# A change to a kernel

A Trainium2 kernel in raw Bass. Each change is traced through the code before it is run; then its result is given, and at the end why.

## The inputs

From the reference program:

~~~python
kernel_name = 'mk_seq_preln_d1_jaxref_r8_f1b352'
~~~

The reference program's inputs, by name, type and shape:

~~~text
L0_attn_x: float32 [8, 512, 128]
L0_attn_g: float32 [1]
L0_attn_uv_w: float32 [640, 128]
L0_attn_gamma: float32 [2, 128]
L0_attn_beta: float32 [2, 128]
L0_attn_w_rel: float32 [255]
L0_attn_o_w: float32 [128, 256]
L0_attn_res_scale: float32 [128]
L0_ffn_gamma: float32 [128]
L0_ffn_beta: float32 [128]
L0_ffn_Wr: float32 [128, 8]
L0_ffn_br: float32 [8]
L0_ffn_W1: float32 [8, 128, 512]
L0_ffn_b1: float32 [8, 512]
L0_ffn_W2: float32 [8, 512, 128]
L0_ffn_b2: float32 [8, 128]
~~~

## The kernel

This version passes the check below. Parts that the changes do not touch are left out, as marked.

~~~python
import concourse.bass as bass
from concourse import mybir
from contextlib import ExitStack
BATCH, L, D, S, E = 8, 512, 128, 128, 256
NE, F, TOPK = 8, 512, 2
P = 128
T = L // P
NT = BATCH * T
ROWS = BATCH * L
REGION = ROWS + P
SLOTS = NE * REGION + P
NSLOT = 16
FIRST, OLD = 5, 6
NA = FIRST * L * TOPK // P - (NE - 1)
NB1 = (OLD * L * TOPK - NA * P + NE * (P - 1)) // P
NB2 = ((OLD + 1) * L * TOPK - NA * P + NE * (P - 1)) // P
LV = 3
NBLK = ROWS * TOPK // P + NE - 1
NB = NBLK - NA
RW = D + 2
NOWHERE = ROWS * TOPK + 808
EPS = 1e-5
POOL_A, POOL0, ROPE, SOFT, TOP, POS = 9, 22, 4, 10, 3, 6
SEG_AT = 8
TABA, TAIL_AT, TABB = 16, 2, 22
HALF = S // 2
PARTS = ((0, 0), (0, 1), (1, 0))
MID_AT, XN_AT, ROUTER_AT, EXP_AT, PREFIX_AT, COUNT_AT = 2, 3, 5, 7, 8, 10
SCATTER_AT, TAILS_AT, ADD_AT, RES_AT = 11, 29, 61, 4
WROW = F + D + T
def build_layer(nc, x, g, uv_w, gamma, beta, w_rel, o_w, res_scale, ffn_gamma, ffn_beta,
                Wr, br, W1, b1, W2, b2, rope_cos, rope_sin, out):
    f32, f32r, u32, i32 = mybir.dt.float32, mybir.dt.float32r, mybir.dt.uint32, mybir.dt.int32
    ALU = mybir.AluOpType
    ACT = mybir.ActivationFunctionType
    AX = mybir.AxisListType.X
    slots = nc.dram_tensor("slots", [SLOTS, RW], f32).ap()
    y2 = nc.dram_tensor("y2", [ROWS * TOPK, D], f32).ap()
    w_long = nc.dram_tensor("w_long", [1, 3 * P], f32).ap()
    NREL = w_rel.shape[1]
    ctx = ExitStack()
    with ctx:
        def sb(name, shape, dt=f32):
            return ctx.enter_context(nc.sbuf_tensor(name, shape, dt))
        def sem(name):
            return ctx.enter_context(nc.semaphore(name))
        def ps(name, shape):
            return ctx.enter_context(nc.psum_tensor(name, shape, f32))
        B_xT, B_m = ps("B_xT", [P, 512]), ps("B_m", [P, 512])
        B_uv, B_S, B_o = ps("B_uv", [P, 1024]), ps("B_S", [P, 2, 512]), ps("B_o", [P, 1024])
        B_T = (B_xT[:, 0:P], B_S[:, 0, 0:P])
        B_h = (B_uv[:, 0:F], B_uv[:, F:2 * F])
        B_y = (B_o[:, 0:D], B_o[:, 512:512 + D])
        ident = sb("ident", [P, P])
        flip = sb("flip", [P, P])
        ones = sb("ones", [P, P])
        before = sb("before", [P, P])
# ... lines 58 to 70 left out
        G = sb("G", [P, 2, 2 * P], f32r)
# ... lines 72 to 74 left out
        g_col = sb("g_col", [P, 1])
        cosT = sb("cosT", [P, L])
        sinT = sb("sinT", [P, L])
        res_rep = sb("res_rep", [P, D])
# ... lines 79 to 82 left out
        W1s = sb("W1s", [P, NE, WROW])
        W2s = sb("W2s", [P, NE * F])
        b1_rows = sb("b1_rows", [NE * T, P])
        b1_min = sb("b1_min", [P, NE * T])
        c_rows = sb("c_rows", [2 * NE + 1, D])
# ... lines 88 to 109 left out
        base2 = sb("base2", [P, L])
        gbase = sb("gbase", [P, 2, L])
        t1 = sb("t1", [P, 2, L])
        w_row = th_u[0:1, 0:3 * P]
        t2 = sb("t2", [P, 2, L])
# ... lines 115 to 117 left out
        K = sb("K", [P, T, L])
# ... lines 119 to 156 left out
        seg_off = sb("seg_off", [P, LV * NE + 1])
        seg_step = sb("seg_step", [P, LV * NE])
        tail_pos = sb("tail_pos", [P, NE], i32)
        ge_a = th_u[:, 0:NA * NE].rearrange("p (n e) -> p n e", n=NA)
        gen_a = th_v[:, 0:NA * NE].rearrange("p (n e) -> p n e", n=NA)
        ge_b = th_u[:, 0:NB * LV * NE].rearrange("p (n e) -> p n e", n=NB)
        gen_b = th_v[:, 0:NB * LV * NE].rearrange("p (n e) -> p n e", n=NB)
        blk_e = sb("blk_e", [P, max(NA, NB)])
        blk_s = sb("blk_s", [P, max(NA, NB)])
        blk_r = sb("blk_r", [P, max(NA, NB)])
        row_tab = sb("row_tab", [P, NBLK], i32)
        w_tab = sb("w_tab", [P, NBLK], i32)
        d_tab = sb("d_tab", [P, NBLK], i32)
        xb = sb("xb", [P, NSLOT, RW])
        xbT = sb("xbT", [P, 2, P])
        hT = K[:, 0:2, :]
        W1c = [b[:, :, :].rearrange("p k l -> p (k l)")[:, 0:WROW] for b in (t1, t2, qk, s_rel)]
        yd = sb("yd", [P, 2, D])
        yb = u2[:, :, :].rearrange("p q l -> p (q l)").rearrange("p (n d) -> p n d", n=NSLOT)
        fin = [x_all[:, b * T * TOPK:(b + 1) * T * TOPK, :].rearrange("p (t k) d -> p t k d", k=TOPK) for b in range(4)]
        fin += [w.rearrange("p k l -> p (k l)").rearrange("p (t k d) -> p t k d", t=T, k=TOPK)
                for w in (gbase[:, :, :], th_v[:, :].rearrange("p (k l) -> p k l", k=2))]
        fin += [v2[:, q, :, :].rearrange("p t (k d) -> p t k d", k=TOPK) for q in range(2)]
        s_dve0, s_act0 = sem("setup_dve_step"), sem("table_loaded")
        s_ld_uvw, s_ld_b1, s_ld_small, s_ld_skew = sem("uvw_loaded"), sem("b1_loaded"), sem("small_loaded"), sem("skew_loaded")
        s_w_row, s_ld_rope, s_ld_rep, s_ld_w1 = sem("bias_row_filled"), sem("rope_loaded"), sem("rep_loaded"), sem("w1_loaded")
        s_ld_w2, s_ld_b2 = sem("w2_loaded"), sem("b2_loaded")
        s_ld_g, s_ld_affine, s_ld_last = sem("g_loaded"), sem("ffn_affine_loaded"), sem("last_bias_loaded")
        s_pool0 = sem("pool_constants")
        s_wT_ps, s_wT = sem("weights_transposed_psum"), sem("weights_transposed")
        s_b1_ps, s_b1 = sem("b1T_ps"), sem("b1T_step")
        s_c_ps, s_c_rows, s_d_ps, s_d = sem("c_rows_ps"), sem("c_rows_ready"), sem("d_ps"), sem("d_ready")
        x_loaded = sem("x_loaded")
        ln1_step, ln1_var, ln1_rstd = sem("ln1_step"), sem("ln1_var"), sem("ln1_rstd")
        mr1_ready, rg_ready, xs_ready, z_ready, res_step = sem("mr1_ready"), sem("rg_ready"), sem("xs_ready"), sem("z_ready"), sem("res_step")
        xT_ps, xT_ready, xT_split = sem("xT_ps"), sem("xT_ready"), sem("xT_split")
        proj_ps, silu_done = sem("proj_ps"), sem("silu_done")
        scaled, rope_step = sem("base_scaled"), sem("rope_step")
        s_ps, k_step = sem("scores_ps"), sem("k_step")
        av_ps, gated, ow_ps, x1_ready = sem("av_ps"), sem("gated"), sem("ow_ps"), sem("x1_ready")
        ln2_step, ln2_var, ln2_rstd = sem("ln2_step"), sem("ln2_var"), sem("ln2_rstd")
        sc2_ready, xs2_ready, acc_ready = sem("sc2_ready"), sem("xs2_ready"), sem("acc_ready")
        xn_copied = (sem("xn_copied_even"), sem("xn_copied_odd"))
        xnT_ps, xnT_ready, logit_ps = sem("xnT_ps"), sem("xnT_ready"), sem("logit_ps")
        soft_step, exp_done = sem("softmax_step"), sem("exp_done")
        top_step, prefix_ps, pos_step = sem("top_step"), sem("prefix_ps"), sem("pos_step")
        scattered = (sem("scattered_even"), sem("scattered_odd"))
        cnt_ps, tabA_step, tabB_step = sem("count_ps"), sem("tableA_step"), sem("tableB_step")
        seg_known = sem("segments_step")
        dump_zeroed, tails = sem("dump_zeroed"), sem("tails_zeroed")
        blk_loaded = [sem(f"blk_loaded{n}") for n in range(NSLOT)]
        blk_stored = [sem(f"blk_stored{n}") for n in range(NSLOT)]
        xbT_ps, xbT_ready = sem("xbT_ps"), sem("xbT_ready")
# ... lines 210 to 219 left out
        def after(eng, s, value):
            if not isinstance(value, int) or value > 0:
                eng.wait_ge(s, value)
        def tok(b):
            return bass.ds(b * T, T)
        def apart(eng):
            eng.sem_inc(takes_wait[eng.engine], 1)
        def pipeline(eng):
            def at(t):
                return [b if 0 <= b < BATCH else None for b in (t + 2, t + 1, t, t - 1)] + [t]
            for t in range(1, BATCH):
                yield at(t)
        def loads_of(n):
            return 16 * (n // NSLOT + 1)
        def puts_below(k, end):
            return 16 * len(range(k, end, NSLOT))
        def y2_rows(b):
            return y2[b * L * TOPK:(b + 1) * L * TOPK, :].rearrange("(t p k) d -> p t (k d)", p=P, k=TOPK)
        def out_rows(b):
            return out[b, :, :].rearrange("(t p) d -> p t d", p=P)
        def zero_tails(eng, experts):
            for e in experts:
                row = eng.value_load(tail_pos[0:1, e:e + 1], min_val=0, max_val=SLOTS - 2 * P)
                eng.dma_start(slots[bass.ds(row, P), :], zrow[:, :]).then_inc(tails, 16)
        @block.sync
        def _(sp):
            def load_x(b):
                if b > 0:
                    sp.wait_ge(x_loaded, 16 * b)
                sp.dma_start(x_all[:, b * T:(b + 1) * T, :],
                             x[b, :, :].rearrange("(t p) d -> p t d", p=P)).then_inc(x_loaded, 16)
            load_x(0)
            sp.dma_start(uvw_raw[:, :, :], uv_w.rearrange("(c p) d -> p c d", p=P)).then_inc(s_ld_uvw, 16)
            with nc.allow_non_contiguous_dma(reason="128 words each, once"):
                sp.dma_start(g_col[:, :], g.partition_broadcast(P)).then_inc(s_ld_g, 16)
                sp.dma_start(b1_rows[:, :], b1.rearrange("e (c p) -> (e c) p", p=P)).then_inc(s_ld_b1, 16)
                load_x(1)
                sp.dma_start(cosT[:, :], rope_cos).then_inc(s_ld_rope, 16)
                for lo, hi in ((0, HALF), (HALF, 0)):
                    sp.dma_start(sinT[lo:lo + HALF, :], rope_sin[hi:hi + HALF, :]).then_inc(s_ld_rope, 16)
                sp.dma_start(W2s[:, :].rearrange("p (e c d) -> p e c d", e=NE, c=T),
                             W2.rearrange("e (c p) d -> p e c d", p=P)).then_inc(s_ld_w2, 16)
                for rep, vector in ((res_rep, res_scale), (br_rep, br)):
                    sp.dma_start(rep[:, :], vector.partition_broadcast(P)).then_inc(s_ld_rep, 16)
                load_x(2)
                sp.dma_start(wr_sb[:, :], Wr).then_inc(s_ld_affine, 16)
                sp.dma_start(fg_col[:, :], ffn_gamma.rearrange("(d a) -> d a", a=1)).then_inc(s_ld_affine, 16)
                sp.dma_start(fb_col[:, :], ffn_beta.rearrange("(d a) -> d a", a=1)).then_inc(s_ld_affine, 16)
            sp.dma_start(c_rows[NE + 1:2 * NE + 1, :], b2).then_inc(s_ld_b2, 16)
            sp.dma_start(W1s[:, :, 0:F],
                         W1.rearrange("e h f -> h e f")).then_inc(s_ld_w1, 16)
            for b in range(3, BATCH):
                load_x(b)
            sp.wait_ge(s_pool0, POOL0)
            sp.dma_start(slots[NE * REGION:SLOTS, :], zrow[:, :]).then_inc(dump_zeroed, 16)
            def copy_rows(b):
                sp.wait_ge(xs2_ready, b + 1)
                after(sp, scattered[b % 2], 16 * TOPK * T * (b // 2))
                sp.dma_start(rows[:, b % 2, 1, :, 0:D], rows[:, b % 2, 0, :, 0:D]).then_inc(xn_copied[b % 2], 16)
            for b in range(BATCH - 1):
                copy_rows(b)
            def load_block(n):
                k = n % NSLOT
                row = sp.value_load(row_tab[0:1, n:n + 1], min_val=0, max_val=SLOTS - P)
                sp.dma_start(xb[:, k, :], slots[bass.ds(row, P), :]).then_inc(blk_loaded[k], 16)
            sp.wait_ge(tabA_step, TABA)
            sp.wait_ge(scattered[0], 16 * TOPK * T * ((FIRST + 1) // 2))
            sp.wait_ge(scattered[1], 16 * TOPK * T * (FIRST // 2))
# ... lines 288 to 316 left out
            def last_load(eng, t):
                eng.dma_start(fin[BATCH - 1][:, t].rearrange("p k d -> p (k d)"),
                              y2_rows(BATCH - 1)[:, t, :]).then_inc(late_loaded[t], 16)
            def last_store(eng, t):
                eng.wait_ge(late_step, 2 * t + 2)
                eng.dma_start(out_rows(BATCH - 1)[:, t, :], acc[:, (BATCH - 1) * T + t, :]).then_inc(stored, 16)
# ... lines 323 to 332 left out
        def _(pool):
            pool.memset(ones[:, :], 1.0).then_inc(s_pool0, 1)
            pool.memset(ident[:, :], 0.0).then_inc(s_pool0, 1)
            pool.memset(eye8[:, :, :], 0.0).then_inc(s_pool0, 1)
            pool.memset(flip[:, :], 0.0).then_inc(s_pool0, 1)
            pool.memset(minus_half[:, :], -0.5).then_inc(s_pool0, 1)
            pool.wait_ge(s_pool0, 5)
            pool.affine_select(out=ident[:, :], in_=ident[:, :], compare_op=ALU.not_equal, fill=1.0,
                               base=0, pattern=[[-1, P]], channel_multiplier=1).then_inc(s_pool0, 1)
            pool.affine_select(out=before[:, :], in_=ones[:, :], compare_op=ALU.is_gt, fill=0.0,
# ... lines 343 to 347 left out
            def later_constants():
                pool.memset(upto[:, :, :], 1.0).then_inc(s_pool0, 1)
                pool.memset(zrow[:, :], 0.0).then_inc(s_pool0, 1)
                pool.memset(own[:, :, :], 0.0).then_inc(s_pool0, 1)
                pool.memset(taken[:, 0:1], 0.0).then_inc(s_pool0, 1)
                pool.iota(iota8[:, :], [[1, NE]], 0, 0, allow_small_or_imprecise_dtypes=True).then_inc(s_pool0, 1)
                pool.iota(region8[:, :], [[REGION, NE]], 0, 0, allow_small_or_imprecise_dtypes=True).then_inc(s_pool0, 1)
                pool.iota(blk_id[:, :], [[1, NBLK]], 0, 0, allow_small_or_imprecise_dtypes=True).then_inc(s_pool0, 1)
                pool.iota(blk128[:, :], [[P, NBLK]], 0, 0, allow_small_or_imprecise_dtypes=True).then_inc(s_pool0, 1)
                pool.iota(dest[:, :, :], [[1, TOPK], [TOPK * P, T]], 0, TOPK,
                          allow_small_or_imprecise_dtypes=True).then_inc(s_pool0, 1)
                pool.wait_ge(s_pool0, POOL_A + 9)
                pool.affine_select(out=upto[:, :, :], in_=upto[:, :, :], compare_op=ALU.is_ge, fill=0.0,
                                   base=0, pattern=[[1, LV * NE], [-1, LV * NE]], channel_multiplier=0).then_inc(s_pool0, 1)
                pool.affine_select(out=own[:, :, :], in_=own[:, :, :], compare_op=ALU.not_equal, fill=1.0,
                                   base=0, pattern=[[-1, NE], [0, P]], channel_multiplier=1).then_inc(s_pool0, 1)
                pool.wait_ge(s_pool0, POOL_A + 11)
                pool.affine_select(out=own[:, :, :], in_=own[:, :, :], compare_op=ALU.is_gt, fill=1.0,
                                   base=NE, pattern=[[0, NE], [0, P]], channel_multiplier=-1).then_inc(s_pool0, 1)
                pool.memset(zrow[:, D:D + 1].bitcast(u32), NOWHERE).then_inc(s_pool0, 1)
                pool.wait_ge(s_pool0, POOL0)
            def ln1_pow(b):
                pool.wait_ge(ln1_var, b + 1)
                after(pool, z_ready, b)
                pool.tensor_tensor(rs1[:, :, :], pw1[:, :, :],
                                   minus_half[:, :].rearrange("p (a t) -> p a t", a=2),
                                   ALU.pow).then_inc(ln1_rstd, 1)
            def residual(b, q):
                pool.wait_ge(z_ready, b + 1)
                pool.tensor_tensor(z[:, q % 2], z[:, q % 2], res_rep[:, :].unsqueeze(1).broadcast_to([P, T, D]),
                                   ALU.mult).then_inc(res_step, 1)
                pool.wait_ge(res_step, 2 * b + 1)
                after(pool, x1_ready, b)
                pool.tensor_tensor(res[:, :, :], z[:, q % 2], x_all[:, tok(b), :], ALU.add).then_inc(res_step, 1)
            def ln2_pow(b):
                pool.wait_ge(ln2_var, b + 1)
                pool.tensor_tensor(rs2[:, :, :], pw2[:, :, :],
                                   minus_half[:, :].rearrange("p (a t) -> p a t", a=2),
                                   ALU.pow).then_inc(ln2_rstd, 1)
            def scatter_tile(b, q, c):
                if c == 0:
                    pool.wait_ge(pos_step, POS * (b + 1))
                    pool.wait_ge(soft_step, SOFT * (b + 1))
                    pool.wait_ge(xn_copied[b % 2], 16 * (b // 2 + 1))
                pool.indirect_dma_start(
                    out=slots, out_offset=bass.IndirectOffsetOnAxis(ap=pos[:, q % 2, c:c + 1], axis=0),
                    in_=rows[:, q % 2, c // T, c % T, :], in_offset=None).then_inc(scattered[b % 2], 16)
            def scatter(b, q):
                for c in range(TOPK * T):
                    scatter_tile(b, q, c)
            ln1_pow(0)
            later_constants()
            ln1_pow(1)
            pool.wait_ge(s_ld_rep, 16 * 2)
            ln1_pow(2)
            residual(0, 0)
            for n, p, a, r, q in pipeline(pool):
                if a is not None and n is not None:
                    residual(a, q)
                if r is not None:
                    ln2_pow(r)
                if n is not None:
                    ln1_pow(n)
                if r is not None and r > 0 and n is not None:
                    scatter(r - 1, q)
                if a == BATCH - 2:
                    residual(a, q)
                    scatter(r - 1, q)
                if a == BATCH - 1:
                    scatter(r - 1, q)
            ln2_pow(BATCH - 1)
            scatter(BATCH - 2, BATCH - 2)
            def put(n):
                k = n % NSLOT
                pool.wait_ge(y_ready, n + 1)
                pool.indirect_dma_start(
                    out=y2, out_offset=bass.IndirectOffsetOnAxis(ap=xb[:, k, D:D + 1].bitcast(u32), axis=0),
                    in_=yb[:, k, :], in_offset=None, bounds_check=ROWS * TOPK - 1,
                    oob_is_err=False).then_inc(blk_stored[k], 16)
# ... lines 427 to 431 left out
        def _(act):
# ... lines 433 to 442 left out
            act.wait_ge(s_ld_skew, 32)
            act.dma_start(w_skew[:, :], bass.AP(tensor=w_long.tensor, offset=0,
                                                ap=[[1, P], [1, 2 * P]])).then_inc(s_ld_skew, 16)
            def evac_xT(b, q):
                act.wait_ge(xT_ps, b + 1)
                after(act, proj_ps, 3 * b - 3)
                nc.scalar.activation(xT[:, q % 2, 0, :], B_xT[:, :], ACT.Copy).then_inc(xT_ready, 1)
            def silu(b, n, q):
                act.wait_ge(proj_ps, 3 * b + n + 1)
                if n == 0:
                    after(act, scaled, 2 * b)
                if n == 1:
                    after(act, gated, b - 1)
# ... lines 456 to 460 left out
            def evac_xnT(b):
                act.wait_ge(xnT_ps, b + 1)
                after(act, logit_ps, b)
                after(act, s_ld_affine, 0 if b else 48)
                nc.scalar.activation(xnT[:, :], B_m[:, :], ACT.Identity, bias=fb_col[:, :],
                                     scale=fg_col[:, :]).then_inc(xnT_ready, 1)
            def exps(b):
                act.wait_ge(soft_step, SOFT * b + 3)
                nc.scalar.activation(th[:, :, :], lm[:, :, :], ACT.Tanh, scale=0.5).then_inc(exp_done, 1)
            def tile_affine(outs, ins, scale, bias, each=None):
                for t in range(T):
                    last = nc.scalar.activation(outs(t), ins(t), ACT.Identity, bias=bias[:, t:t + 1],
                                                scale=scale[:, t:t + 1])
                    if each is not None and t < T - 1:
                        last.then_inc(each, 1)
                return last
            def scaled_x(b):
                act.wait_ge(rg_ready, 2 * b + 2)
                after(act, xT_ps, b)
                apart(act)
                tile_affine(lambda t: xs[:, t, :], lambda t: x_all[:, bass.ds(b * T + t, 1), :].rearrange("p a d -> p (a d)"),
                            rg, mrg, xs_ready).then_inc(xs_ready, 1)
            def first_norm(b, q):
                act.wait_ge(mr1_ready, b + 1)
                after(act, res_step, 2 * b - 2)
                apart(act)
                tile_affine(lambda t: z[:, q % 2, t, :], lambda t: x_all[:, bass.ds(b * T + t, 1), :].rearrange("p a d -> p (a d)"),
                            rs1[:, 0, :], mr1).then_inc(z_ready, 1)
            def squares(b, j):
                act.wait_ge(s_ps, 4 * b + j + 1)
                after(act, k_step, 8 * b + 2 * j - 2)
                after(act, s_ld_last, 0 if b else 16)
                nc.scalar.activation(s_rel[:, j % 2, :], B_S[:, j % 2, :], ACT.Relu, bias=w_last[:, :]).then_inc(k_step, 1)
                if j == 0:
                    after(act, av_ps, b)
                act.wait_ge(k_step, 8 * b + 2 * j + 1)
                nc.scalar.activation(K[:, j, :], s_rel[:, j % 2, :], ACT.Square).then_inc(k_step, 1)
            def scale_base(b):
                after(act, s_ld_small, 0 if b else 32)
                act.wait_ge(silu_done, 3 * b + 1)
                after(act, rope_step, ROPE * b - 1)
                for k in range(2):
                    nc.scalar.activation(gbase[:, k, :], base2[:, :], ACT.Identity, bias=gb[:, 1, k:k + 1],
                                         scale=gb[:, 0, k:k + 1]).then_inc(scaled, 1)
            def residual_of_ffn(i):
                act.wait_ge(sc2_ready, i // T + 1)
                act.wait_ge(xs2_ready, i // T + 1)
                nc.scalar.activation(acc[:, i, :], acc[:, i, :], ACT.Identity, bias=mr2[:, i:i + 1],
                                     scale=sc2[:, i:i + 1]).then_inc(acc_ready, 1)
            def evac_d(h):
                act.wait_ge(s_d_ps, h + 1)
                nc.scalar.activation(d_b1[:, 4 * h:4 * h + 4, 0:D], B_m[:, :].rearrange("p (e d) -> p e d", d=D),
                                     ACT.Copy).then_inc(s_d, 1)
            def weights_of(n):
# ... lines 515 to 523 left out
            def block_input(n):
                act.wait_ge(xbT_ps, n + 1)
                after(act, h_ps, n - 1)
                nc.scalar.activation(xbT[:, n % 2, :], B_T[n % 2], ACT.Identity, bias=fb_col[:, :],
                                     scale=fg_col[:, :]).then_inc(xbT_ready, 1)
            def weighted(n):
                act.wait_ge(yd_ready, n + 1)
                nc.scalar.activation(yb[:, n % NSLOT, :], yd[:, n % 2, :], ACT.Copy,
                                     scale=xb[:, n % NSLOT, D + 1:D + 2]).then_inc(y_ready, 1)
# ... lines 533 to 578 left out
                if n is not None:
                    silu(n, 0, q)
            for n in range(NBLK + 2):
                if n + 2 < NBLK:
                    weights_of(n + 2)
                if n >= 2:
                    weighted(n - 2)
                if n + 2 < NBLK:
                    block_input(n + 2)
                if n == XN_AT:
                    evac_xnT(BATCH - 1)
                if n % 2 == 0 and RES_AT <= n < RES_AT + 2 * NT:
                    residual_of_ffn((n - RES_AT) // 2)
                if n == EXP_AT:
                    exps(BATCH - 1)
            for k in range(NSLOT):
                act.wait_ge(blk_stored[k], puts_below(k, NBLK))
            for t in (1, 3):
                act.dma_start(fin[BATCH - 1][:, t].rearrange("p k d -> p (k d)"),
                              y2_rows(BATCH - 1)[:, t, :]).then_inc(late_loaded[t], 16)
            for t in (1, 3):
                act.wait_ge(late_step, 2 * t + 2)
                act.dma_start(out_rows(BATCH - 1)[:, t, :], acc[:, (BATCH - 1) * T + t, :]).then_inc(stored, 16)
        @block.tensor
        def _(te):
            te.wait_ge(s_pool0, POOL_A)
            te.wait_ge(s_ld_uvw, 32)
            for c in range(4):
                last = nc.tensor.transpose(B_uv[:, c * P:(c + 1) * P], uvw_raw[:, c, :], ident[:, :])
            nc.tensor.transpose(B_uv[:, 4 * P:5 * P], uvw_raw[:, 4, :], ident[:, :])
            for c in range(2):
                last = nc.tensor.transpose(B_uv[:, 640 + c * P:768 + c * P], ow_raw[:, c * P:(c + 1) * P], ident[:, :])
            last.then_inc(s_wT_ps, 1)
            te.wait_ge(s_ld_b1, 16)
            nc.tensor.transpose(B_m[:, 0:NE * T], b1_rows[:, :], ident[0:NE * T, 0:NE * T]).then_inc(s_b1_ps, 1)
            def bias_window():
                te.wait_ge(s_ld_skew, 48)
                for s in range(2):
                    d = 1 - s
                    last = nc.tensor.matmul(B_o[:, s * P:(s + 1) * P], w_skew[:, d * P:(d + 1) * P], flip[:, :],
                                            start=True, stop=True)
                last.then_inc(s_wT_ps, 1)
            def constant_rows(experts):
                if 0 in experts:
                    te.wait_ge(s_b1, 4)
                    te.wait_ge(s_ld_w2, 16)
                for e in experts:
                    for c in range(T):
                        i = e * T + c
                        last = nc.tensor.matmul(B_m[0:NE + 1, P:2 * P], b1_cols[:, i, :], W2s[:, i * D:(i + 1) * D],
                                                start=(i == 0), stop=(i == NE * T - 1))
                if NE - 1 in experts:
                    last.then_inc(s_c_ps, 1)
            def constants_of(h):
                if h == 0:
                    te.wait_ge(s_c_rows, 1)
                    te.wait_ge(s_pool0, POOL0)
                    te.wait_ge(s_ld_b2, 16)
                after(te, s_d, h)
                for i in range(4):
                    last = nc.tensor.matmul(B_m[:, i * D:(i + 1) * D], own[:, 4 * h + i, :], c_rows[:, :],
                                            start=True, stop=True)
                last.then_inc(s_d_ps, 1)
            def transpose_x(b):
                after(te, silu_done, 3 * b - 2)
                for t in range(T):
                    te.wait_ge(xs_ready, T * b + t + 1)
                    last = nc.tensor.transpose(B_xT[:, t * P:(t + 1) * P], xs[:, t, :], ident[:, :])
                last.then_inc(xT_ps, 1)
            def project_base(b, q):
                te.wait_ge(xT_split, b + 1)
                for k, (w_part, x_part) in enumerate(PARTS):
                    last = nc.tensor.matmul(B_xT[:, :], uvT[:, w_part, 4 * P:5 * P], xT[:, q % 2, x_part, :],
                                            start=(k == 0), stop=(k == len(PARTS) - 1))
                last.then_inc(proj_ps, 1)
            def project_u(b, q):
                after(te, silu_done, 3 * b)
                for c in range(2):
                    for k, (w_part, x_part) in enumerate(PARTS):
                        last = nc.tensor.matmul(B_uv[:, c * 512:(c + 1) * 512], uvT[:, w_part, c * P:(c + 1) * P],
                                                xT[:, q % 2, x_part, :], start=(k == 0), stop=(k == len(PARTS) - 1))
                last.then_inc(proj_ps, 1)
            def project_v(b, q):
                te.wait_ge(silu_done, 3 * b + 2)
                for t in range(T):
                    for k, (x_part, w_part) in enumerate(PARTS):
                        last = nc.tensor.matmul(B_uv[:, t * E:(t + 1) * E], xT[:, q % 2, x_part, t * P:(t + 1) * P],
                                                uvT[:, w_part, E:2 * E], start=(k == 0), stop=(k == len(PARTS) - 1))
                last.then_inc(proj_ps, 1)
            def scores(b):
                te.wait_ge(rope_step, ROPE * (b + 1))
                for j in range(T):
                    if not isinstance(b, int) or 4 * b + j >= 2:
                        te.wait_ge(k_step, 8 * b + 2 * j - 3)
                    varies = (2 - j) * P
                    last = nc.tensor.matmul(B_S[:, j % 2, :], qk[:, 1, j * P:(j + 1) * P], qk[:, 0, :],
                                            start=True, stop=True)
                    if varies > 0:
                        for part in range(2):
                            last = nc.tensor.matmul(B_S[:, j % 2, L - varies:], ident_r[:, :], G[:, part, 0:varies],
                                                    start=False, stop=(part == 1), skip_group_check=True)
                    last.then_inc(s_ps, 1)
            def attend(b, q, tiles):
                if 0 in tiles:
                    te.wait_ge(silu_done, 3 * b + 3)
                    after(te, x1_ready, b)
                for j in tiles:
                    te.wait_ge(k_step, 8 * b + 2 * j + 2)
                    for c in range(2):
                        last = nc.tensor.matmul(B_o[:, c * 512:(c + 1) * 512], v2[:, q % 2, j, c * P:(c + 1) * P],
                                                K[:, j, :], start=(j == 0), stop=(j == T - 1))
                if T - 1 in tiles:
                    last.then_inc(av_ps, 1)
            def output(b):
                te.wait_ge(gated, b + 1)
                for t in range(T):
                    for c in range(2):
                        last = nc.tensor.matmul(B_o[:, t * P:(t + 1) * P], go[:, c, t * P:(t + 1) * P], owT[:, c, :],
                                                start=(c == 0), stop=(c == 1))
                last.then_inc(ow_ps, 1)
            def transpose_xn(b, q):
                after(te, pos_step, POS * (b - 1) + 1)
                if b == 0:
                    te.wait_ge(s_d, 2)
                te.wait_ge(xs2_ready, b + 1)
                for t in range(T):
                    last = nc.tensor.transpose(B_m[:, t * P:(t + 1) * P], rows[:, q % 2, 0, t, 0:D], ident[:, :])
                last.then_inc(xnT_ps, 1)
            def router(b):
                te.wait_ge(xnT_ready, b + 1)
                for t in range(T):
                    last = nc.tensor.matmul(B_m[:, t * NE:(t + 1) * NE], xnT[:, t * P:(t + 1) * P], wr_sb[:, :],
                                            start=True, stop=True)
                last.then_inc(logit_ps, 1)
            def prefix(b):
                te.wait_ge(top_step, TOP * (b + 1))
                nc.tensor.matmul(B_m[:, 0:T * NE], before_r[:, :], sel[:, :, :], start=True, stop=False)
                for t in range(T - 1):
                    nc.tensor.matmul(B_m[:, (t + 1) * NE:T * NE], ones_r[:, :],
                                     sel[:, t, :].unsqueeze(1).broadcast_to([P, T - 1 - t, NE]),
                                     start=False, stop=False, skip_group_check=True)
                last = nc.tensor.matmul(B_m[:, 0:T * NE], ones_r[:, :], selcum[:, :].unsqueeze(1).broadcast_to([P, T, NE]),
                                        start=False, stop=True)
                last.then_inc(prefix_ps, 1)
            def count(i, batches):
                te.wait_ge(pos_step, POS * batches)
                nc.tensor.matmul(B_m[:, 0:NE], ones_r[:, :], selcum[:, :], start=True, stop=True).then_inc(cnt_ps, 1)
            def block_rows(n):
                te.wait_ge(blk_loaded[n % NSLOT], loads_of(n))
                after(te, xbT_ready, n - 1)
                if n == 0:
                    te.wait_ge(silu_done, 3 * BATCH)
                if n == 1:
                    te.wait_ge(k_step, 8 * BATCH - 3)
                nc.tensor.transpose(B_T[n % 2], xb[:, n % NSLOT, 0:D], ident[:, :]).then_inc(xbT_ps, 1)
            def hidden(n):
                te.wait_ge(W1c_ready, n + 1)
                te.wait_ge(xbT_ready, n + 1)
                after(te, h_ready, n - 1)
                for c in range(T):
                    last = nc.tensor.matmul(B_h[n % 2][:, c * P:(c + 1) * P], W1c[n % 4][:, c * P:(c + 1) * P],
                                            xbT[:, n % 2, :], start=True, stop=True)
                last.then_inc(h_ps, 1)
            def expert_out(n):
                w = te.value_load(w_tab[0:1, n:n + 1], min_val=0, max_val=(NE - 1) * F)
                te.wait_ge(h_ready, n + 1)
                after(te, yd_ready, n - 1)
                if n == 0:
                    te.wait_ge(x1_ready, BATCH)
                for c in range(T):
                    last = nc.tensor.matmul(B_y[n % 2], hT[:, n % 2, c * P:(c + 1) * P],
                                            W2s[:, bass.ds(w + c * D, D)], start=(c == 0), stop=(c == T - 1))
                last.then_inc(y_ps, 1)
            transpose_x(0)
            bias_window()
            te.wait_ge(s_wT, 2)
            project_base(0, 0)
            project_u(0, 0)
            constant_rows((0, 1))
            project_v(0, 0)
            constant_rows((2,))
            te.wait_ge(s_wT, 4)
            scores(0)
            transpose_x(1)
            constant_rows((3, 4))
            project_base(1, 1)
            project_u(1, 1)
            constant_rows((5, 6, 7))
            attend(0, 0, (0, 1))
            constants_of(0)
            transpose_x(2)
            attend(0, 0, (2,))
            constants_of(1)
            attend(0, 0, (3,))
            project_v(1, 1)
            project_base(2, 2)
            output(0)
            for n, p, a, r, q in pipeline(te):
                if a == BATCH - 2:
                    count(0, FIRST)
                if a == BATCH - 1:
                    count(1, OLD)
                scores(a)
                if p is not None:
                    project_u(p, q + 1)
                attend(a, q, (0, 1))
                if a == BATCH - 2:
# ... lines 786 to 827 left out
        def _(dve):
            def chain(s, total, b):
                count = [0]
                def link(ins, wait=True):
                    count[0] += 1
                    assert count[0] <= total
                    ins.then_inc(s, 1)
                    if wait:
                        dve.wait_ge(s, total * b + count[0])
                return link
            tt, ts, stt = nc.vector.tensor_tensor, nc.vector.tensor_scalar, nc.vector.scalar_tensor_tensor
            cp, red = nc.vector.tensor_copy, nc.vector.tensor_reduce
            def scan_constants():
                dve.wait_ge(s_pool0, POOL_A)
                cp(ones_r[:, :], ones[:, :])
                cp(before_r[:, :], before[:, :])
                ts(selcum[:, :], ones[:, 0:NE], 0.0, None, ALU.mult).then_inc(s_dve0, 1)
            def bias_row():
                dve.wait_ge(s_ld_skew, 16)
                cp(w_row[:, NREL:], w_row[:, NREL - 1:NREL].broadcast_to([1, 3 * P - NREL])).then_inc(s_w_row, 1)
            def weights_high():
                dve.wait_ge(s_wT_ps, 1)
                cp(uvT[:, 0, :], B_uv[:, 0:640]).then_inc(s_wT, 1)
            def weights_low():
                dve.wait_ge(s_wT, 1)
                tt(uvT[:, 1, :], B_uv[:, 0:640], uvT[:, 0, :].bitcast(f32), ALU.subtract)
                cp(owT[:, :, :], B_uv[:, 640:896].rearrange("p (c d) -> p c d", c=2)).then_inc(s_wT, 1)
            def expert_bias():
                dve.wait_ge(s_b1_ps, 1)
                ts(d_b1[:, :, D:D + T], B_m[:, 0:NE * T].rearrange("p (e c) -> p e c", e=NE), -1.0, None,
                   ALU.mult).then_inc(s_b1, 1)
                ts(b1_min[:, :], B_m[:, 0:NE * T], 0.0, None, ALU.min).then_inc(s_b1, 1)
                ts(b1_cols[:, :, NE:NE + 1].rearrange("p i m -> p (i m)"), B_m[:, 0:NE * T], 0.0, None,
                   ALU.max).then_inc(s_b1, 1)
                dve.wait_ge(s_b1, 2)
                ecm = [P, NE, T, NE]
                tt(b1_cols[:, :, 0:NE].rearrange("p (e c) m -> p e c m", c=T),
                   b1_min[:, :].rearrange("p (e c) -> p e c", c=T).unsqueeze(3).broadcast_to(ecm),
                   eye8[:, :, :].unsqueeze(2).broadcast_to(ecm), ALU.mult).then_inc(s_b1, 1)
            def bias_window():
                dve.wait_ge(s_wT_ps, 2)
                cp(ident_r[:, :], ident[:, :])
                dve.wait_ge(s_ld_last, 16)
                ts(G[:, 0, :], B_o[:, 0:2 * P], w_last[:, :], None, ALU.subtract).then_inc(s_wT, 1)
                dve.wait_ge(s_wT, 3)
                stt(G[:, 1, :], B_o[:, 0:2 * P], w_last[:, :], G[:, 0, :].bitcast(f32), ALU.subtract,
                    ALU.subtract).then_inc(s_wT, 1)
            def ln1_stats(b):
                link = chain(ln1_step, 3, b)
                dve.wait_ge(x_loaded, 16 * b + 16)
                for t in range(T):
                    last = nc.vector.bn_stats(st1[:, t, :], x_all[:, bass.ds(b * T + t, 1), :].rearrange("p a d -> p (a d)"))
                link(last)
                apart(dve)
                for t in range(T):
                    last = nc.vector.bn_aggr(mv1[:, t, :], st1[:, t, :])
                link(last)
                ts(pw1[:, 0, :], mv1[:, :, 1], EPS, None, ALU.add)
                link(ts(c1[:, :], mv1[:, :, 1], EPS * EPS, EPS ** 3, ALU.mult, ALU.add))
                tt(pw1[:, 1, :], mv1[:, :, 1], c1[:, :], ALU.max).then_inc(ln1_var, 1)
            def ln1_apply(b):
                dve.wait_ge(ln1_rstd, b + 1)
                after(dve, z_ready, b)
                stt(mr1[:, :], mv1[:, :, 0], -1.0, rs1[:, 0, :], ALU.mult, ALU.mult).then_inc(mr1_ready, 1)
                after(dve, xs_ready, T * b)
                ts(rg[:, :], rs1[:, 1, :], g_col[:, :], None, ALU.mult).then_inc(rg_ready, 1)
                dve.wait_ge(rg_ready, 2 * b + 1)
                stt(mrg[:, :], mv1[:, :, 0], -1.0, rg[:, :], ALU.mult, ALU.mult).then_inc(rg_ready, 1)
            def xT_rest(b, q):
                dve.wait_ge(xT_ready, b + 1)
                tt(xT[:, q % 2, 1, :], B_xT[:, :], xT[:, q % 2, 0, :].bitcast(f32), ALU.subtract).then_inc(xT_split, 1)
            both = [P, 2, L]
            def rope_cos(b):
                dve.wait_ge(s_ld_rope, 48)
                dve.wait_ge(scaled, 2 * b + 2)
                after(dve, rope_step, ROPE * b)
                tt(t1[:, :, :], gbase[:, :, :], cosT[:, :].unsqueeze(1).broadcast_to(both),
                   ALU.mult).then_inc(rope_step, 1)
            def rope_sin(b):
                after(dve, rope_step, ROPE * b)
                dve.wait_ge(scaled, 2 * b + 2)
                for lo, hi in ((0, HALF), (HALF, 0)):
                    tt(t2[lo:lo + HALF, :, :], gbase[hi:hi + HALF, :, :],
                       sinT[hi:hi + HALF, :].unsqueeze(1).broadcast_to([HALF, 2, L]), ALU.mult).then_inc(rope_step, 1)
            def rope_sum(b):
                dve.wait_ge(rope_step, ROPE * b + 3)
                after(dve, s_ps, 4 * b)
                tt(qk[:, :, :], t1[:, :, :], t2[:, :, :], ALU.add).then_inc(rope_step, 1)
            def gate(b, q):
                dve.wait_ge(av_ps, b + 1)
                after(dve, ow_ps, b)
                tt(go[:, :, :], B_o[:, :].rearrange("p (c l) -> p c l", c=2),
                   u2[:, q % 2, :].rearrange("p (c l) -> p c l", c=2), ALU.mult).then_inc(gated, 1)
            def ln2_stats(b):
                link = chain(ln2_step, 2, b)
                dve.wait_ge(ow_ps, b + 1)
                dve.wait_ge(res_step, 2 * b + 2)
                x1 = acc[:, tok(b), :]
                stt(x1, B_o[:, 0:T * D].rearrange("p (t d) -> p t d", t=T), 1.0 / S, res[:, :, :],
                    ALU.mult, ALU.add).then_inc(x1_ready, 1)
# ... lines 928 to 937 left out
            def ln2_apply(b, q):
                dve.wait_ge(ln2_rstd, b + 1)
                ts(sc2[:, tok(b)], rs2[:, 0, :], 1.0, None, ALU.add)
                stt(mr2[:, tok(b)], mv2[:, :, 0], -1.0, rs2[:, 0, :], ALU.mult, ALU.mult).then_inc(sc2_ready, 1)
                after(dve, scattered[b % 2], 16 * TOPK * T * (b // 2))
                for t in range(T):
                    last = ts(rows[:, q % 2, 0, t, 0:D], acc[:, b * T + t, :], mv2[:, t, 0:1], rs2[:, 1, t:t + 1],
                              ALU.subtract, ALU.mult)
                last.then_inc(xs2_ready, 1)
            def logits(b):
                link = chain(soft_step, SOFT, b)
                dve.wait_ge(logit_ps, b + 1)
                link(tt(lg[:, :, 0:NE], B_m[:, 0:T * NE].rearrange("p (t e) -> p t e", t=T),
                        br_rep[:, :].unsqueeze(1).broadcast_to([P, T, NE]), ALU.add))
                for t in range(T):
# ... lines 953 to 958 left out
                link(last)
                return link
            def softmax(b, q, link):
                dve.wait_ge(exp_done, b + 1)
                link(ts(em[:, :, :], th[:, :, :], -1.0, 1.0, ALU.mult, ALU.add))
                link(nc.vector.reciprocal(em[:, :, :], em[:, :, :]))
                link(stt(ex[:, :, :], th[:, :, :], 1.0, em[:, :, :], ALU.add, ALU.mult))
                link(red(sm[:, :], ex[:, :, 0:NE], AX, ALU.add))
                link(nc.vector.reciprocal(ri[:, :], sm[:, :]))
                link(tt(rows[:, q % 2, :, :, D + 1:D + 2].rearrange("p k t a -> p t (k a)"), ex[:, :, NE:NE + TOPK],
                        ri[:, :].unsqueeze(2).broadcast_to([P, T, TOPK]), ALU.mult), wait=False)
            def top(b):
                link = chain(top_step, TOP, b)
                ktne = [P, TOPK, T, NE]
                link(cp(idf[:, :, :], i8[:, :, 0:TOPK].rearrange("p t k -> p k t")))
                link(tt(pick[:, :, :, :], iota8[:, :].unsqueeze(1).unsqueeze(1).broadcast_to(ktne),
                        idf[:, :, :].unsqueeze(3).broadcast_to(ktne), ALU.is_equal))
                link(tt(sel[:, :, :], pick[:, 0, :, :], pick[:, 1, :, :], ALU.add), wait=False)
            def positions(b, q):
                link = chain(pos_step, POS, b)
                dve.wait_ge(prefix_ps, b + 1)
                link(tt(pe[:, :, :], B_m[:, 0:T * NE].rearrange("p (t e) -> p t e", t=T),
                        region8[:, :].unsqueeze(1).broadcast_to([P, T, NE]), ALU.add))
                link(red(ssum[:, :], sel[:, :, :].bitcast(f32).rearrange("p t e -> p e t"), AX, ALU.add))
# ... lines 983 to 990 left out
            def table_a():
                count = [0]
                def tab(ins):
                    count[0] += 1
                    ins.then_inc(tabA_step, 1)
                    dve.wait_ge(tabA_step, count[0])
                    return count[0]
                pne = [P, NA, NE]
                dve.wait_ge(cnt_ps, 1)
                tab(cp(cnt[:, :], B_m[:, 0:NE]))
                yield
                tab(cp(cnt_i[:, 0, :], cnt[:, :]))
# ... lines 1003 to 1019 left out
            def segments():
                count = [0]
                def link(ins):
                    count[0] += 1
                    ins.then_inc(seg_known, 1)
                    dve.wait_ge(seg_known, count[0])
                dve.wait_ge(cnt_ps, 2)
                link(cp(cnt[:, :], B_m[:, 0:NE]))
                yield
                link(ts(cnt_i[:, 1, :], cnt[:, :], float(P - 1), None, ALU.add))
# ... lines 1030 to 1035 left out
                dve.wait_ge(cnt_ps, 3)
                link(cp(cnt[:, :], B_m[:, 0:NE]))
                assert count[0] == SEG_AT
                yield
# ... lines 1040 to 1045 left out
            def last_residual(q):
                dve.wait_ge(z_ready, BATCH)
                tt(z[:, q % 2], z[:, q % 2], res_rep[:, :].unsqueeze(1).broadcast_to([P, T, D]),
                   ALU.mult).then_inc(res_step, 1)
                dve.wait_ge(res_step, 2 * BATCH - 1)
                tt(res[:, :, :], z[:, q % 2], x_all[:, tok(BATCH - 1), :], ALU.add).then_inc(res_step, 1)
            def table_b():
                count = [0]
                def tab(ins):
                    count[0] += 1
                    ins.then_inc(tabB_step, 1)
                    dve.wait_ge(tabB_step, count[0])
                    return count[0]
                pns = [P, NB, LV * NE]
                dve.wait_ge(cnt_ps, 4)
                tab(cp(cnt[:, :], B_m[:, 0:NE]))
                assert tab(tt(tail_pos[:, :], cnt[:, :], region8[:, :], ALU.add)) == TAIL_AT
                tab(ts(cnt_i[:, 0, :], cnt[:, :], float(P - 1), None, ALU.add))
# ... lines 1064 to 1087 left out
                tab(ts(w_tab[:, NA:], blk_s[:, 0:NB], float(NE - 1), float(F), ALU.min, ALU.mult))
                assert tab(ts(d_tab[:, NA:], blk_s[:, 0:NB], float(NE - 1), float(WROW), ALU.min, ALU.mult)) == TABB
                yield
            def hidden_relu(n):
                dve.wait_ge(h_ps, n + 1)
                after(dve, y_ps, n - 1)
                if n == 0:
                    dve.wait_ge(av_ps, BATCH)
                tt(hT[:, n % 2, :].rearrange("p (c r) -> p c r", c=T), B_h[n % 2].rearrange("p (c r) -> p c r", c=T),
                   W1c[n % 4][:, F + D:F + D + T].unsqueeze(2).broadcast_to([P, T, P]), ALU.max).then_inc(h_ready, 1)
            def expert_sum(n):
                dve.wait_ge(y_ps, n + 1)
                after(dve, y_ready, n - 1)
                tt(yd[:, n % 2, :], B_y[n % 2], W1c[n % 4][:, F:F + D], ALU.add).then_inc(yd_ready, 1)
            def add_choice(i):
                b, k = i // TOPK, i % TOPK
                a = acc[:, b * T:(b + 1) * T, :]
                if k == 0:
                    dve.wait_ge(acc_ready, T * (b + 1))
                    dve.wait_ge(fin_loaded[b], 16)
                else:
                    dve.wait_ge(fin_step, i)
                tt(a, a, fin[b][:, :, k, :], ALU.add).then_inc(fin_step, 1)
            bias_row()
            ln1_stats(0)
            scan_constants()
            weights_high()
            dve.wait_ge(s_ld_g, 16)
            ln1_apply(0)
            weights_low()
            expert_bias()
            xT_rest(0, 0)
            bias_window()
            ln1_stats(1)
            rope_cos(0)
            rope_sin(0)
            ln1_apply(1)
            rope_sum(0)
            ln1_stats(2)
            xT_rest(1, 1)
            ln1_apply(2)
            rope_cos(1)
            dve.wait_ge(s_c_ps, 1)
            cp(c_rows[0:NE + 1, :], B_m[0:NE + 1, P:2 * P]).then_inc(s_c_rows, 1)
            rope_sin(1)
            rope_sum(1)
            xT_rest(2, 2)
            gate(0, 0)
            ln2_stats(0)
            dve.wait_ge(s_dve0, 1)
            dve.wait_ge(s_pool0, POOL0)
            dve.wait_ge(s_ld_rep, 16 * 2)
            first_table, rest = table_a(), segments()
            for n, p, a, r, q in pipeline(dve):
                if n is not None:
                    ln1_stats(n)
                if a == BATCH - 2:
# ... lines 1145 to 1208 left out
_INS = ["L0_attn_x", "L0_attn_g", "L0_attn_uv_w", "L0_attn_gamma", "L0_attn_beta", "L0_attn_w_rel",
        "L0_attn_o_w", "L0_attn_res_scale", "L0_ffn_gamma", "L0_ffn_beta", "L0_ffn_Wr", "L0_ffn_br",
        "L0_ffn_W1", "L0_ffn_b1", "L0_ffn_W2", "L0_ffn_b2"]
def rope_tables():
    import numpy as np
    inv_freq = np.float32(10000.0) ** (np.arange(HALF, dtype=np.float32) / np.float32(HALF))
    angle = (np.arange(L, dtype=np.float32)[None, :] * inv_freq[:, None]).astype(np.float64)
    cos, sin = np.cos(angle).astype(np.float32), np.sin(angle).astype(np.float32)
    return np.concatenate([cos, cos]), np.concatenate([-sin, sin])
def kernel(**inputs):
    import numpy as np
# ... lines 1220 to 1225 left out
    args = [nc.dram_tensor(name, a.shape, mybir.dt.from_np(a.dtype), kind="ExternalInput").ap()
            for name, a in arrays.items()]
    out = nc.dram_tensor("out", (BATCH, L, D), mybir.dt.float32, kind="ExternalOutput").ap()
    build_layer(nc, *args, out)
    r = run_bass_kernel_spmd(nc, [arrays], core_ids=[0])
    return r.results[0]["out"]
~~~

## The check

Each version is built for the chip and then run in the instruction-level simulator with its race detector on. The run must end, and the outputs must be finite and agree with the reference within bounds. A version can fail by a data race, a semaphore race, a deadlock, NaN or inf, wrong values, a read of memory that it has not written, or a refusal by the build. The simulator fills memory that was never written with NaN and refuses most reads of bytes that still belong to an earlier tile. The race detector takes semaphore waits and drains, with what follows from them, as order. Queue order serves between TensorE's matmuls and transposes, except in the row-tile case below; on another engine it does not order a compute instruction's write after an earlier compute instruction's read, whatever the distance. It also counts as data races, when nothing orders them, two engines on one PSUM bank and 32-partition quadrant, reads included; two matmuls from different row tiles of one tiling mode into one bank and quadrant; and two Pool instructions in which different Q7 cores both read or both write the same 16 partitions, the cores being counted from each operand's start partition. A wait on an engine's compute instruction covers its earlier compute instructions. Most reads of SBUF or PSUM bytes last written under another tensor's name are refused, padding included.

## Change 1, to the kernel above

~~~diff
--- before.py
+++ after.py
@@ -251,14 +251,17 @@
             load_x(0)
             sp.dma_start(uvw_raw[:, :, :], uv_w.rearrange("(c p) d -> p c d", p=P)).then_inc(s_ld_uvw, 16)
             with nc.allow_non_contiguous_dma(reason="128 words each, once"):
+                sp.dma_start(b1_rows[:, :], b1.rearrange("e (c p) -> (e c) p", p=P)).then_inc(s_ld_b1, 16)
                 sp.dma_start(g_col[:, :], g.partition_broadcast(P)).then_inc(s_ld_g, 16)
-                sp.dma_start(b1_rows[:, :], b1.rearrange("e (c p) -> (e c) p", p=P)).then_inc(s_ld_b1, 16)
+                def load_W2(lo, hi):
+                    sp.dma_start(W2s[:, lo * F:hi * F].rearrange("p (e c d) -> p e c d", e=hi - lo, c=T),
+                                 W2[lo:hi].rearrange("e (c p) d -> p e c d", p=P)).then_inc(s_ld_w2, 16)
+                load_W2(0, 2)
                 load_x(1)
                 sp.dma_start(cosT[:, :], rope_cos).then_inc(s_ld_rope, 16)
                 for lo, hi in ((0, HALF), (HALF, 0)):
                     sp.dma_start(sinT[lo:lo + HALF, :], rope_sin[hi:hi + HALF, :]).then_inc(s_ld_rope, 16)
-                sp.dma_start(W2s[:, :].rearrange("p (e c d) -> p e c d", e=NE, c=T),
-                             W2.rearrange("e (c p) d -> p e c d", p=P)).then_inc(s_ld_w2, 16)
+                load_W2(2, NE)
                 for rep, vector in ((res_rep, res_scale), (br_rep, br)):
                     sp.dma_start(rep[:, :], vector.partition_broadcast(P)).then_inc(s_ld_rep, 16)
                 load_x(2)
@@ -396,8 +399,9 @@
                 for c in range(TOPK * T):
                     scatter_tile(b, q, c)
             ln1_pow(0)
+            ln1_pow(1)
+            pool.wait_ge(rope_step, ROPE)
             later_constants()
-            ln1_pow(1)
             pool.wait_ge(s_ld_rep, 16 * 2)
             ln1_pow(2)
             residual(0, 0)
@@ -602,6 +606,8 @@
         @block.tensor
         def _(te):
             te.wait_ge(s_pool0, POOL_A)
+            te.wait_ge(s_ld_b1, 16)
+            nc.tensor.transpose(B_m[:, 0:NE * T], b1_rows[:, :], ident[0:NE * T, 0:NE * T]).then_inc(s_b1_ps, 1)
             te.wait_ge(s_ld_uvw, 32)
             for c in range(4):
                 last = nc.tensor.transpose(B_uv[:, c * P:(c + 1) * P], uvw_raw[:, c, :], ident[:, :])
@@ -609,8 +615,6 @@
             for c in range(2):
                 last = nc.tensor.transpose(B_uv[:, 640 + c * P:768 + c * P], ow_raw[:, c * P:(c + 1) * P], ident[:, :])
             last.then_inc(s_wT_ps, 1)
-            te.wait_ge(s_ld_b1, 16)
-            nc.tensor.transpose(B_m[:, 0:NE * T], b1_rows[:, :], ident[0:NE * T, 0:NE * T]).then_inc(s_b1_ps, 1)
             def bias_window():
                 te.wait_ge(s_ld_skew, 48)
                 for s in range(2):
@@ -622,6 +626,8 @@
                 if 0 in experts:
                     te.wait_ge(s_b1, 4)
                     te.wait_ge(s_ld_w2, 16)
+                if 2 in experts:
+                    te.wait_ge(s_ld_w2, 32)
                 for e in experts:
                     for c in range(T):
                         i = e * T + c
@@ -749,14 +755,15 @@
                     last = nc.tensor.matmul(B_y[n % 2], hT[:, n % 2, c * P:(c + 1) * P],
                                             W2s[:, bass.ds(w + c * D, D)], start=(c == 0), stop=(c == T - 1))
                 last.then_inc(y_ps, 1)
+            constant_rows((0,))
             transpose_x(0)
             bias_window()
             te.wait_ge(s_wT, 2)
             project_base(0, 0)
             project_u(0, 0)
-            constant_rows((0, 1))
+            constant_rows((1,))
+            constant_rows((2,))
             project_v(0, 0)
-            constant_rows((2,))
             te.wait_ge(s_wT, 4)
             scores(0)
             transpose_x(1)
@@ -898,7 +905,13 @@
                 tt(xT[:, q % 2, 1, :], B_xT[:, :], xT[:, q % 2, 0, :].bitcast(f32), ALU.subtract).then_inc(xT_split, 1)
             both = [P, 2, L]
             def rope_cos(b):
-                dve.wait_ge(s_ld_rope, 48)
+                if b == 0:
+                    dve.wait_ge(s_ld_rope, 48)
+                    for k in range(2):
+                        dve.wait_ge(scaled, k + 1)
+                        last = tt(t1[:, k, :], gbase[:, k, :], cosT[:, :], ALU.mult)
+                    last.then_inc(rope_step, 1)
+                    return
                 dve.wait_ge(scaled, 2 * b + 2)
                 after(dve, rope_step, ROPE * b)
                 tt(t1[:, :, :], gbase[:, :, :], cosT[:, :].unsqueeze(1).broadcast_to(both),
@@ -1111,11 +1124,11 @@
             bias_row()
             ln1_stats(0)
             scan_constants()
-            weights_high()
+            expert_bias()
             dve.wait_ge(s_ld_g, 16)
             ln1_apply(0)
+            weights_high()
             weights_low()
-            expert_bias()
             xT_rest(0, 0)
             bias_window()
             ln1_stats(1)
~~~

### Trace

1. The hunks, in order.
 - SP loads: `b1_rows` now precedes `g_col`. `W2s` is split into `load_W2(0, 2)` (columns 0 to 1023) and `load_W2(2, NE)` (columns 1024 to 4095), each adding 16 to `s_ld_w2`.
 - Pool: `ln1_pow(1)` moves ahead of `later_constants()`, and a wait `rope_step >= ROPE` (4) is added between them.
 - PE start: the b1 transpose into `B_m[:, 0:32]` moves before the uvw transposes.
 - `constant_rows`: a wait of 32 on `s_ld_w2` is added for expert 2; the 16 wait stays for expert 0.
 - PE order: `constant_rows((0,))` runs before `transpose_x(0)`, and experts 1 and 2 run before `project_v(0, 0)`.
 - `rope_cos(0)`: two halves of `t1`, with waits `scaled` 1 and 2.
 - DVE: `expert_bias` moves up, and `weights_high` moves after `ln1_apply(0)`.

2. Is every byte of `W2s` still loaded? The first load has e=2, c=4, d=128, so 1024 columns at `0:2*F`. The second has e=6, so 3072 columns at `2*F:8*F`. Together they make 4096 and do not overlap. Expert e in `constant_rows` reads `W2s[:, i*D:(i+1)*D]` with i=4e..4e+3, so experts 0 and 1 read columns 0 to 1023 and expert 2 starts at 1024. The split falls exactly where the waits assume.

3. Which increments can meet the wait of 16? The PE executes `te.wait_ge(s_ld_w2, 16)` for expert 0. The semaphore receives 16 from load A (experts 0 and 1) and 16 from load B (experts 2 to 7). What stands between A and B on SP? After A comes `load_x(1)`, which executes `sp.wait_ge(x_loaded, 16)`. That wait is about `load_x(0)`, issued before A, and says nothing of A. Then come `cosT`, two `sinT` loads and B. No `wait_ge(s_ld_w2, 16)` appears on SP.

4. Could queue position order A before B? The Trainium skill, on why a DMA adds 16, says each participating SDMA engine posts its own increment, and that two DMAs in flight on one semaphore can let a wait pass before the earlier one has fully landed. It also says completion is not FIFO per issuing engine. A has outer dimension 128, so k=16, and so has B. A schedule: 15 engines finish A and one engine still lags in A, while another engine has already finished its share of B. The value is 15+1=16, and the PE passes with one engine's partitions of A not landed.

5. Is B held back by something outside SP? B is issued by SP alone, and the PE's reading of expert 0 does not gate it. If the PE reaches its wait late, both loads are certainly issued. If it reaches it early, A may still be in flight when B is issued, since only `x_loaded >= 16` separates them. The wait of 16 is therefore one that different increments can meet. The later wait of 32 is the full total and is sound, but expert 0 (and expert 1, which has no wait of its own) reads before it.

6. Does the passing code share one semaphore between unordered loads with a partial wait? `load_x` places `wait_ge(x_loaded, 16 * b)` before each further load, which makes partial values unambiguous. `s_ld_rope` is waited at 48 with three loads, `s_ld_rep` at 32 with two, and `s_ld_affine` at 48 with three; all are totals. Before the change `s_ld_w2` had one load and a wait of 16, a total as well. The new form alone has a partial wait with no order, so the suspicion stands.

7. Deadlock through the new Pool wait? `rope_step` reaches 4 after `rope_sum(0)` on DVE. Before that, DVE runs `ln1_apply(1)`, needing `ln1_rstd` 2, and `ln1_pow(1)` is now ahead of the wait. It needs `z_ready` 1 from ACT's `first_norm(0)`, which needs `mr1_ready` 1. The ACT order is left out. The printed waits on POOL0 are SP's dump store, `constants_of(0)` after `scores(0)`, and DVE after `ln2_stats(0)`; none precedes `rope_sum(0)`. No cycle among printed lines.

8. Deadlock at PE's early `constant_rows((0,))`? It needs `s_b1` 4. DVE: `bias_row`, `ln1_stats(0)`, `scan_constants`, then `expert_bias`, which waits `s_b1_ps` 1 from the PE's transpose, already issued. `weights_high` comes after, but the PE issued the uvw transposes earlier. This closes.

9. `B_m` bank: the transpose writes columns 0 to 31, and DVE reads them three times. The PE's next write there waits `s_b1 >= 4`, whose last increment follows those reads. The group starts at i=0 and stops at i=31; the next writer of `B_m` is `constants_of`, after `s_c_rows`. The matmuls between go to `B_xT`, `B_uv`, `B_o` and `B_S`. Moving experts 0 and 2 changes no flag.

10. `rs1` in `ln1_pow(1)`: DVE's `rg` reads of batch 0 precede `ln1_stats(1)`, whose `ln1_var` 2 Pool waits for; ACT's reads are covered by `z_ready` 1. Ordered.

11. `rope_cos(0)`: `scaled` 1 and 2 come from ACT in order, each for its own `gbase` half. DVE writes both `t1` halves and increments once, so `rope_sum` still waits for 3 = 1+2. `weights_low` still waits `s_wT` 1, and `expert_bias` reads `eye8` after the `POOL_A` wait of `scan_constants`.

12. Weighing: one fault was found, the partial wait of 16 on `s_ld_w2` shared by two loads in flight. It is met early, at the PE's first `constant_rows`. Its structure does not depend on timing, so a detector of waits that different increments can meet should report it; it could also be seen as a race on `W2s`, but the ambiguity lies in the semaphore. The forecast is a semaphore race.

Verdict before the run: it fails with a semaphore race (chance of passing: 6 in 100).

### Result

The version failed with a semaphore race.

~~~text
SemaphoreRace: PE (I-4026) waits for semaphore $110 w2_loaded >= 16, which can be met by SP (I-56) (incremented it to 16) and also by SP (I-62) (incremented it to 32): on hardware the wait may pass after either.
~~~

## Trying a fix

Steps 3 to 5 found it: PE's I-4026 is expert 0's wait of 16 on `w2_loaded`; SP's I-56 and I-62 are `load_W2(0, 2)` and `load_W2(2, NE)`. The repair must order the second increment after the first, as `load_x` does, while keeping the split.

~~~diff
--- before.py
+++ after.py
@@ -262,4 +262,5 @@
                 for lo, hi in ((0, HALF), (HALF, 0)):
                     sp.dma_start(sinT[lo:lo + HALF, :], rope_sin[hi:hi + HALF, :]).then_inc(s_ld_rope, 16)
+                sp.wait_ge(s_ld_w2, 16)
                 load_W2(2, NE)
                 for rep, vector in ((res_rep, res_scale), (br_rep, br)):
~~~

SP issues the second load only after the first has given its full 16, so a wait of 16 counts the first load alone and a wait of 32 counts both. The first load waits for no other engine, so the new SP wait closes no cycle. What remains is a fault hidden so far, such as the Pool wait on `rope_step` closing a cycle through left-out ACT lines. The printed lines show none. Chance of passing: 86 in 100.

The patched version passed the check.

The run confirms that the wait on SP clears the race. It cures the fault but adds more order than needed: the second load and every later SP load wait for the first, and the overlap of the two `W2s` loads is given up. "The repair must order the second increment after the first" is too strong: a semaphore for each load would also do. The patched version was not run on a chip.

## Why change 1 failed

An increment that a wait does not count is safe when it is ordered after that wait or after the increments counted; otherwise, if it is large enough, like the second load's 16 here, it can stand in for them. The ground is the Trainium skill's DMA page: two DMAs in flight on one semaphore can fill each other's count. Before the change one load fed `s_ld_w2`, so the wait was for its total. A chip could be harmed: the PE could multiply stale `W2s` partitions into `c_rows`. Not run on a chip.

The trace in hindsight. The forecast was right. Steps 3 to 5 decided it, and they hold. Step 6 is right about the semaphores it names: they are waited at totals, or serialised as `x_loaded` is. It passes over `s_ld_skew`, which the printed code waits for at 16, 32 and 48; only the last of its loads is printed, issued after ACT's wait of 32.

Step 7 rested on left-out ACT lines, and said so. Its list of the printed waits on `POOL0` misses Pool's own, the last line of `later_constants()`; that wait is for Pool's own instructions and closes no cycle. The patched version keeps the Pool wait, the early `constant_rows((0,))`, the moved `expert_bias` and the halves in `rope_cos(0)`, and it passed with all of them together: the simulator's check found no fault in what steps 7 to 11 cover. The trace named no second fault.

To carry over. When one DMA is split into several on the same semaphore, check every wait below the new total: each increment that it does not count must be ordered after the wait or after the increments that it counts, or go to another semaphore.
